# A change to a kernel

A Trainium2 kernel in raw Bass for eight cores. Each change is traced through the code before it is run; then its result is given, and at the end why.

## The inputs

From the reference program:

~~~python
kernel_name = 'mk_seq_postln_d1_jaxref_1024_c1c411'
~~~

The reference program's inputs, by name, type and shape, before any split over the cores:

~~~text
L0_attn_hidden_states: float32 [4, 4096, 1024]
L0_attn_Wq: float32 [256, 1024]
L0_attn_Wk: float32 [256, 1024]
L0_attn_Wv: float32 [1024, 1024]
L0_attn_Wo: float32 [1024, 1024]
L0_attn_gamma: float32 [16]
L0_attn_beta: float32 [16]
L0_ffn_Wp1: float32 [1024, 128]
L0_ffn_bp1: float32 [128]
L0_ffn_Wp2: float32 [128, 8]
L0_ffn_bp2: float32 [8]
L0_ffn_W1: float32 [8, 1024, 2048]
L0_ffn_b1: float32 [8, 2048]
L0_ffn_W2: float32 [8, 2048, 1024]
L0_ffn_b2: float32 [8, 1024]
L0_ffn_Wo: float32 [1024, 1024]
L0_ffn_bo: float32 [1024]
~~~

## The kernel

This version passes the check below. Parts that the changes do not touch are left out, as marked.

~~~python
import numpy as np
import concourse.bass as bass
import concourse.mybir as mybir
from concourse.bass_utils import run_bass_kernel_spmd
from contextlib import ExitStack
F32 = mybir.dt.float32
BF16 = mybir.dt.bfloat16
I32 = mybir.dt.int32
AF = mybir.ActivationFunctionType
ALU = mybir.AluOpType
AX = mybir.AxisListType
B, T, D = 4, 4096, 1024
H, FD, HD = 16, 16, 64
F = 2048
E = 8
NAV = 128
EPS_LN = 1e-5
EPS_Z = 1e-10
NO = 16
NX = 6
VW = 65
POS = [4 * ((c // 2) % 4) + 2 * (c // 8) + c % 2 for c in range(H)]
HEAD = [POS.index(p) for p in range(H)]
# ... lines 24 to 26 left out
T_ORDER = [("kq", 0), ("qfT", 0), ("qfT", 1), ("kq", 1), ("rt", 0)]
for _i in range(NO):
    T_ORDER += [("kq", _i + 2)] if _i + 2 < NO else []
    T_ORDER += [("oT", _i)]
    T_ORDER += [("qfT", 2 * _i + 2)] if _i + 1 < NO else []
    T_ORDER += [("rt", {1: 2, 2: 4, 3: 6}[_i])] if _i in (1, 2, 3) else []
    T_ORDER += [("qfT", 2 * _i + 3)] if _i + 1 < NO else []
    T_ORDER += [("rt", {0: 1, 1: 3, 2: 5}[_i])] if _i in (0, 1, 2) else []
    T_ORDER += [("x1T", _i - 12)] if _i >= 12 else []
T_AT = {u: n for n, u in enumerate(T_ORDER)}
NT = len(T_ORDER)
def p_o(i, half):
    return half if i == 0 else 3 * i + 1 + half
def p_wo(i):
    return 3 * i + 6 if i < NO - 1 else 49
def p_out(i):
    return 50 + i
def g_h(st, ft):
    return 28 * st + ft
def g_x1T(st, tc):
    return 28 * st + 16 + tc
def g_r(st, dt):
    return 28 * st + (20 if st < 3 else 16) + dt
SEMS = ("iota setup cst wo wo2_0 wo2_1 qf_last one wkc wqc qk_ps v_ps st_ps sq var std cr v kf pre pre8 stot "
        "sfree qf8 eo eoz xlb t_ps t s_ps s p_ps p qf mask var1 std1 rstd1 x1 wp rt1 rt2 rt3 rt4 rt5 idx bias "
        "w2 g_ps g bo xb var2 std2 y st0 st1 m0 wk0 wk1 wk2 wk3 wq0 wq1 wq2 wq3 wv0 wv1 wv2 wv3 "
        "x0 x1b x2 x3 x4 x5 xr0 xr1 xr2 w1").split()
def build_nc():
    nc = bass.Bass("TRN2", target_bir_lowering=False)
    d = {}
    for name, shape in [
        ("xo", [NO, 128, 1024]), ("xw", [NO, 128, 1024]), ("xres", [T // 2, D]), ("xl", [128, 8]),
        ("cmask", [1, 1]), ("wq", [128, 2048]), ("wk", [128, 2048]), ("wv", [128, 8192]), ("wo", [128, 8192]),
        ("gamma", [1, FD]), ("beta", [1, FD]),
        ("wp1", [128, 1024]), ("bp1", [128, 1]), ("wp2", [NAV, E]), ("bp2", [1, E]),
        ("W1", [E * 1024, F]), ("W2", [E * F, D]), ("b1", [E * 128, 16]), ("b2", [E * 128, 8]),
        ("wo2", [128, 8192]), ("bo", [1, D]),
    ]:
        d[name] = nc.dram_tensor(name, shape, F32, kind="ExternalInput").ap()
    out_h = nc.dram_tensor("out", [T // 2, D], F32, kind="ExternalOutput").ap()
    with ExitStack() as stack:
        en = stack.enter_context
        WP = en(nc.sbuf_tensor("wproj", [128, 18432], BF16))
        WO = en(nc.sbuf_tensor("wo_h", [128, 8192], BF16))
        VX = en(nc.sbuf_tensor("vx", [128, NO * 1040], BF16))
        XN = en(nc.sbuf_tensor("xn", [128, NO * 768], BF16))
        PRE = en(nc.sbuf_tensor("pre", [128, NO * 1300], BF16))
        FQ = en(nc.sbuf_tensor("feat", [128, 2 * 2176], BF16))
        QFT = en(nc.sbuf_tensor("qfT", [128, 2 * 2048], BF16))
        KQ = en(nc.sbuf_tensor("kq", [128, 2 * 896], BF16))
        ATT = en(nc.sbuf_tensor("att", [128, 2 * 2048], BF16))
        XR = en(nc.sbuf_tensor("xr", [128, 3 * 1024], F32))
        OSB = en(nc.sbuf_tensor("osb", [128, 2 * 1024], BF16))
        OT0 = en(nc.sbuf_tensor("oT", [128, 1024], BF16))
        X1T = en(nc.sbuf_tensor("x1T", [128, 4096], BF16))
        CF = en(nc.sbuf_tensor("cf", [128, C_N], F32))
        ident = en(nc.sbuf_tensor("ident", [128, 128], BF16))
        one = en(nc.sbuf_tensor("one", [128, 1], BF16))
        io = en(nc.sbuf_tensor("io", [128, 48], I32))
        tmp = en(nc.sbuf_tensor("tmp", [128, 64], F32))
        st = en(nc.sbuf_tensor("st", [128, 128], F32))
        rtf = en(nc.sbuf_tensor("rtf", [128, 256], F32))
        rtb = en(nc.sbuf_tensor("rtb", [128, 48], BF16))
        idx = en(nc.sbuf_tensor("idx", [128, 32], I32))
        p01 = en(nc.psum_tensor("p01", [128, 1024], F32))
        p23 = en(nc.psum_tensor("p23", [128, 1024], F32))
        p45 = en(nc.psum_tensor("p45", [128, 1024], F32))
        p67 = en(nc.psum_tensor("p67", [128, 1024], F32))
        s = {nm: en(nc.semaphore("s_" + nm)) for nm in SEMS}
        blk = en(nc.Block())
        wqk3 = WP[:, 0:4096].rearrange("p (k n) -> p k n", n=512)
        wv3 = WP[:, 4096:12288].rearrange("p (k n) -> p k n", n=1024)
        xt = [WP[:, 12288 + 1024 * i:12288 + 1024 * (i + 1)] for i in range(NX)]
        W1E = WP[:, 0:16384]
        HSB = WO
# ... lines 102 to 104 left out
        OT = [OT0[:], XN[:, 9728:10752]]
        xe = [XN[:, 10752 + 512 * i:10752 + 512 * (i + 1)] for i in range(2)]
        qx = [XN[:, 8960 + 384 * i:8960 + 384 * (i + 1)] for i in range(2)]
        pre = [PRE[:, 1300 * i:1300 * (i + 1)] for i in range(NO)]
        wstage = [PRE[:, 0:4096].bitcast(F32), PRE[:, 4096:8192].bitcast(F32)]
        W2E = PRE[:, 0:16384]
        WO2 = XN[:, 0:8192]
        RT = XN[:, 8192:12288]
        kf = [FQ[:, 2176 * i:2176 * (i + 1)] for i in range(2)]
        XB = FQ[:, 0:4096].bitcast(F32)
        soth = QFT[:, 0:2600].bitcast(F32)
        YO = QFT[:, 0:4096].bitcast(F32)
        sqb = ATT[:, 0:1024].bitcast(F32)
        crb = ATT[:, 1024:2048].bitcast(F32)
        cgb = ATT[:, 2048:2560]
        qfl = XR[0:1, 2048:3072].bitcast(BF16)
        WP1 = WP[:, 16384:18432].bitcast(F32)
        qfl8 = OSB[0:1, 0:128]
        xnl = OSB[0:1, 128:512]
        stf = X1T[:, 0:2600].bitcast(F32)
        STOT = X1T[:, 2600:3900]
        olast = OSB[0:1, 1024:2048]
        iod = X1T[:, 0:256].bitcast(I32)
        att = [ATT[:, 2048 * i:2048 * (i + 1)] for i in range(2)]
        BO = OSB[:, 0:2048].bitcast(F32)
        xr = [XR[:, 1024 * i:1024 * (i + 1)] for i in range(3)]
        kT = [KQ[:, 896 * i:896 * i + 256] for i in range(2)]
        qeo = [KQ[:, 896 * i + 256:896 * i + 768] for i in range(2)]
        qf8T = [KQ[:, 896 * i + 768:896 * i + 896] for i in range(2)]
        gam = CF[:, C_GB:C_GB + 16]
        bet = CF[:, C_GB + 16:C_GB + 32]
        mask8 = CF[:, C_M8:C_M8 + 260]
        onesf = CF[:, C_ONE:C_ONE + 128]
        qkb = [p23[:, 512:1024], p45[:, 0:512]]
        vb = [p45[:, 512:1024], p67[:, 0:512], p67[:, 512:1024]]
        sthi = p23[:, 0:390]
        pp = [p01, p23]
        sb = [p45[:, 0:512], p45[:, 512:1024]]
        tb = [p67[:, 0:512], p67[:, 512:1024]]
        gb = sb + tb
        xsem = [s[n] for n in ("x0", "x1b", "x2", "x3", "x4", "x5")]
        def stcol(pos):
            return p01[:, (pos // 7) * 512 + (pos % 7) * 65:][:, 0:65] if pos < 14 else sthi[:, (pos - 14) * 65:][:, 0:65]
        def window(a, off, dims):
            return bass.AP(a.tensor, a.offset + off, [[a.ap[0][0], a.ap[0][1]]] + dims)
        @blk.gpsimd
        def _(eng):
# ... lines 152 to 156 left out
            def load_x(ci):
                if ci >= NX:
                    eng.wait_ge(s["v_ps"], 2 * (ci - NX) + 2)
                src = d["xo"][ci] if ci < NO else d["xw"][ci - NO]
                eng.dma_start(xt[ci % NX], src).then_inc(xsem[ci % NX], 16)
            def own_rows(j):
                eng.wait_ge(s["pre"], j + 1)
                if j == 0:
                    eng.wait_ge(s["setup"], 1)
                eng.tensor_tensor(pre[j][:, 1040:1300], pre[j][:, 1040:1300], mask8, ALU.mult).then_inc(s["pre8"], 1)
            eng.memset(XN[:, 10752:11776], 0.0).then_inc(s["eoz"], 1)
            load_x(0)
# ... lines 169 to 179 left out
            def even_odd(i):
                x4 = xe[i % 2].rearrange("p (b a g f) -> p b a g f", a=2, g=8, f=16)
                q4 = xn[i][:, 0:256].rearrange("p (b g f) -> p b g f", g=8, f=16)
                if i >= 2:
                    eng.wait_ge(s["t_ps"], T_AT["kq", i - 2] + 1)
                if i == 0:
                    eng.wait_ge(s["kf"], 2 * NO)
                for a in range(2):
                    ins = eng.tensor_copy(x4[:, :, a, a::2, :], q4[:, :, a::2, :])
                ins.then_inc(s["eo"], 1)
            def masks(i, u0):
                for u in (u0, u0 + 1):
                    eng.wait_ge(s["s"], 4 * i + u + 1)
                    a4 = att[i % 2][:, 512 * u:512 * (u + 1)]
                    eng.affine_select(a4, a4, pattern=[[0, 4], [1, 128]], compare_op=ALU.is_ge, fill=0.0,
                                      base=0, channel_multiplier=-1).then_inc(s["mask"], 1)
            def load_w1(k):
                eng.indirect_dma_start(W1E[:, 2048 * k:2048 * (k + 1)], None, d["W1"],
                                       bass.IndirectOffsetOnAxis(ap=idx[:, k:k + 1], axis=0)).then_inc(s["w1"], 16)
            def load_w2(f):
                eng.wait_ge(s["p_ps"], p_o((2048 * (f + 1) - 1) // 2600, 1) + 1)
                eng.indirect_dma_start(W2E[:, 1024 * f:1024 * (f + 1)], None, d["W2"],
                                       bass.IndirectOffsetOnAxis(ap=idx[:, 8 + f:9 + f], axis=0)).then_inc(s["w2"], 16)
            eng.wait_ge(s["eoz"], 1)
            even_odd(0)
# ... lines 205 to 208 left out
            for i in range(NO):
# ... lines 210 to 214 left out
                if i == 4:
                    eng.wait_ge(s["idx"], 1)
                    eng.indirect_dma_start(CF[:, C_B1:C_B1 + 16], None, d["b1"],
                                           bass.IndirectOffsetOnAxis(ap=idx[:, 24:25], axis=0)).then_inc(s["bias"], 16)
                    eng.indirect_dma_start(CF[:, C_B2:C_B2 + 8], None, d["b2"],
                                           bass.IndirectOffsetOnAxis(ap=idx[:, 24:25], axis=0)).then_inc(s["bias"], 16)
                if 4 <= i < 8:
                    load_w1(2 * i - 8)
                    load_w1(2 * i - 7)
                if i in (9, 10, 11, 12):
                    for f in range(3 * (i - 9), 3 * (i - 9) + 3):
                        load_w2(f)
                if i == 13:
                    for f in range(12, 14):
                        load_w2(f)
                if i == 14:
                    for f in range(14, 16):
                        load_w2(f)
                    eng.wait_ge(s["t_ps"], T_AT["kq", 10] + 1)
                    eng.dma_start(WO2[:, 0:4096], d["wo2"][:, 0:4096]).then_inc(s["wo2_0"], 16)
                    eng.dma_start(WO2[:, 4096:8192], d["wo2"][:, 4096:8192]).then_inc(s["wo2_1"], 16)
            eng.wait_ge(s["bo"], 1)
            for i in range(NO):
                eng.wait_ge(s["x1"], i + 1)
                if i >= 2:
                    eng.wait_ge(s["var2"], i - 1)
                eng.tensor_tensor(XB[:, 1024 * (i % 2):1024 * (i % 2 + 1)], vx[i][:, 0:1024], BO,
                                  ALU.add).then_inc(s["xb"], 1)
        @blk.sync
        def _(eng):
            for j in range(4):
                eng.dma_start(wstage[0][:, 512 * j:512 * (j + 1)],
                              d["wk"][:, 512 * j:512 * (j + 1)]).then_inc(s["wk%d" % j], 16)
            for off, nm, n in ((C_GB, "gamma", 16), (C_GB + 16, "beta", 16), (C_M, "cmask", 1), (C_BP2, "bp2", 8)):
                eng.dma_start(CF[:, off:off + n], d[nm].broadcast_to([128, n])).then_inc(s["cst"], 16)
            for off, nm, n in ((C_XL, "xl", 8), (C_WP2, "wp2", 8), (C_BP1, "bp1", 1)):
                eng.dma_start(CF[:, off:off + n], d[nm]).then_inc(s["cst"], 16)
            for j in range(4):
                eng.dma_start(wstage[1][:, 512 * j:512 * (j + 1)],
                              d["wq"][:, 512 * j:512 * (j + 1)]).then_inc(s["wq%d" % j], 16)
            eng.wait_ge(s["v_ps"], 4 * NO)
            eng.dma_start(WP1, d["wp1"]).then_inc(s["wp"], 16)
            for i in range(NO):
                if i == 2:
                    eng.wait_ge(s["t_ps"], T_AT["rt", 0] + 1)
                if i >= 3:
                    eng.wait_ge(s["x1"], i - 2)
                eng.dma_start(xr[i % 3], d["xres"][128 * i:128 * (i + 1), :]).then_inc(s["xr%d" % (i % 3)], 16)
            eng.wait_ge(s["t_ps"], T_AT["oT", NO - 1] + 1)
            eng.dma_start(BO, d["bo"].broadcast_to([128, D])).then_inc(s["m0"], 16)
            for i in range(NO):
                eng.wait_ge(s["y"], i + 1)
                eng.dma_start(out_h[128 * i:128 * (i + 1), :],
                              YO[:, 1024 * (i % 2):1024 * (i % 2 + 1)]).then_inc(s["st%d" % (i % 2)], 16)
            eng.wait_ge(s["st0"], 8 * 16)
            eng.wait_ge(s["st1"], 8 * 16)
        @blk.tensor
        def _(eng):
            def project(ci):
                x = xt[ci % NX]
                eng.wait_ge(xsem[ci % NX], 16 * (ci // NX + 1))
                if ci == 0:
                    eng.wait_ge(s["wkc"], 4)
                if ci == NO:
                    eng.wait_ge(s["wqc"], 4)
                if ci >= 2:
                    eng.wait_ge(s["cr"], ci - 1)
                c0 = 256 if ci < NO else 0
                for k in range(8):
                    ins = eng.matmul(qkb[ci % 2][:, c0:512], x[:, 128 * k:128 * (k + 1)], wqk3[:, k, c0:512],
                                     start=(k == 0), stop=(k == 7))
# ... lines 286 to 325 left out
            def tuse(name, i):
                n = T_AT[name, i]
                if n >= 2:
                    eng.wait_ge(s["t"], n - 1)
                return tb[n % 2]
            def kq(i):
                t = tuse("kq", i).bitcast(BF16)
                eng.wait_ge(s["qf8"], i + 1)
                eng.wait_ge(s["eo"], i + 1)
                for b in range(2):
                    eng.transpose(t[:, 128 * b:128 * (b + 1)], xn[i][:, 256 + 128 * b:384 + 128 * b], ident[:])
                for b in range(4):
                    eng.transpose(t[:, 256 + 128 * b:384 + 128 * b], xe[i % 2][:, 128 * b:128 * (b + 1)], ident[:])
                eng.transpose(t[:, 768:896], kf[i % 2][:, 2048:2176], ident[:]).then_inc(s["t_ps"], 1)
            def qfT(i, half):
                t = tuse("qfT", 2 * i + half).bitcast(BF16)
                eng.wait_ge(s["qf"], i + 1)
                for p in range(8):
                    c = HEAD[8 * half + p]
                    ins = eng.transpose(t[:, 128 * p:128 * (p + 1)], kf[i % 2][:, 128 * c:128 * (c + 1)], ident[:])
                ins.then_inc(s["t_ps"], 1)
            def scores(i, u):
                n = 4 * i + u
                if u == 0:
                    eng.wait_ge(s["t"], T_AT["kq", i] + 1)
                if n >= 2:
                    eng.wait_ge(s["s"], n - 1)
                for b in range(2):
                    ins = eng.matmul(sb[n % 2][:, 256 * b:256 * (b + 1)], kT[i % 2][32 * u:32 * (u + 1), 128 * b:128 * (b + 1)],
                                     qeo[i % 2][32 * u:32 * (u + 1), 256 * b:256 * (b + 1)], start=True, stop=True,
                                     skip_group_check=True, tile_position=(32 * u, 0))
                ins.then_inc(s["s_ps"], 1)
            def output(i, half):
# ... lines 359 to 361 left out
                else:
                    eng.wait_ge(s["sfree"], 1)
                eng.wait_ge(s["t"], T_AT["qfT", 2 * i + half] + 1)
                if half == 0:
                    eng.wait_ge(s["pre8"], i + 1)
# ... lines 367 to 384 left out
                ins.then_inc(s["p_ps"], 1)
            def oT(i):
                t = tuse("oT", i).bitcast(BF16)
                eng.wait_ge(s["p"], p_o(i, 1) + 1)
                for k in range(8):
                    ins = eng.transpose(t[:, 128 * k:128 * (k + 1)], OSB[:, 1024 * (i % 2) + 128 * k:1024 * (i % 2) + 128 * (k + 1)],
                                        ident[:])
                ins.then_inc(s["t_ps"], 1)
            def wo(i, w):
                n = p_wo(i)
                if w == 0:
                    eng.wait_ge(s["p"], n - 1)
                    eng.wait_ge(s["t"], T_AT["oT", i] + 1)
                for k in range(8):
                    ins = eng.matmul(pp[n % 2][:, 512 * w:512 * (w + 1)], OT[i % 2][:, 128 * k:128 * (k + 1)],
                                     WO[:, 1024 * k + 512 * w:1024 * k + 512 * (w + 1)], start=(k == 0), stop=(k == 7))
                if w == 1:
                    ins.then_inc(s["p_ps"], 1)
            def x1T(t, i):
                eng.wait_ge(s["x1"], i + 1)
                for k in range(8):
                    ins = eng.transpose(t[:, 128 * k:128 * (k + 1)], vx[i][:, 128 * k:128 * (k + 1)], ident[:])
                return ins
            def router(n):
                if n == 0:
                    t = tuse("rt", 0)
                    eng.wait_ge(s["qf_last"], 1)
                    for c in range(17):
                        src = qfl[:, 128 * c:128 * (c + 1)] if c < 16 else qfl8
                        ins = eng.matmul(t[:, c:c + 1], src, one[0:1, 0:1], start=True, stop=True)
                    ins.then_inc(s["t_ps"], 1)
                    return
                t = tuse("rt", n)
                if n == 1:
                    eng.wait_ge(s["p"], 4)
                    for k in range(8):
                        ins = eng.matmul(t[:, k:k + 1], olast[:, 128 * k:128 * (k + 1)], one[0:1, 0:1], start=True, stop=True)
                elif n == 2:
                    eng.wait_ge(s["t"], T_AT["rt", 1] + 1)
                    for m in range(8):
                        for k in range(8):
                            ins = eng.matmul(t[:, m:m + 1], WO[:, 1024 * k + 128 * m:1024 * k + 128 * (m + 1)],
                                             rtb[:, 32 + k:33 + k], start=(k == 0), stop=(k == 7))
                elif n == 3:
                    eng.wait_ge(s["rt1"], 1)
                    ins = eng.matmul(t[:, 0:1], onesf, rtf[:, 16:17], start=True, stop=True)
                elif n == 4:
                    eng.wait_ge(s["rt2"], 1)
                    ins = eng.matmul(t[:, 0:1], onesf, rtf[:, 34:35], start=True, stop=True)
                elif n == 5:
                    eng.wait_ge(s["rt3"], 1)
                    for k in range(8):
                        ins = eng.matmul(t[:, 0:1], WP1[:, 128 * k:128 * (k + 1)], rtf[:, 40 + k:41 + k],
                                         start=(k == 0), stop=(k == 7))
                else:
                    eng.wait_ge(s["t"], T_AT["rt", 5] + 1)
                    ins = eng.matmul(t[:, 0:8], rtf[:, 64:192], CF[:, C_WP2:C_WP2 + 8], start=True, stop=True)
                ins.then_inc(s["t_ps"], 1)
            def router_out(half):
                if half == 0:
                    eng.wait_ge(s["stot"], 1)
                    eng.wait_ge(s["t"], T_AT["rt", 0] + 1)
                eng.wait_ge(s["p"], half + 1)
                bank = pp[half]
# ... lines 449 to 470 left out
            for i in range(NO):
# ... lines 472 to 496 left out
                if i >= 12:
                    x1T(tuse("x1T", i - 12).bitcast(BF16), i - 12).then_inc(s["t_ps"], 1)
            wo(NO - 1, 0)
            wo(NO - 1, 1)
            x1t3 = X1T[:].rearrange("p (k t) -> p k t", t=512)
            def guse(n):
                if n >= 4:
                    eng.wait_ge(s["g"], n - 3)
                return gb[n % 4]
# ... lines 506 to 508 left out
            for sc in range(4):
                if sc > 0:
                    eng.wait_ge(s["g"], g_x1T(sc - 1, 3) + 1)
                for ft in range(16):
                    g = guse(g_h(sc, ft))
                    for k in range(8):
                        ins = eng.matmul(g, W1E[:, 2048 * k + 128 * ft:2048 * k + 128 * (ft + 1)], x1t3[:, k, :],
                                         start=(k == 0), stop=(k == 7))
                    ins.then_inc(s["g_ps"], 1)
                if sc < 3:
                    for tc in range(4):
                        g = guse(g_x1T(sc, tc))
                        x1T(g.bitcast(BF16), 4 * sc + 4 + tc).then_inc(s["g_ps"], 1)
                if sc == 0:
                    eng.wait_ge(s["w2"], 16 * 16)
                for dt in range(8):
                    g = guse(g_r(sc, dt))
                    for f in range(16):
                        if dt == 0:
                            eng.wait_ge(s["g"], g_h(sc, f) + 1)
                        ins = eng.matmul(g, W2E[:, 1024 * f + 128 * dt:1024 * f + 128 * (dt + 1)], HSB[:, 512 * f:512 * (f + 1)],
                                         start=(f == 0), stop=(f == 15))
                    ins.then_inc(s["g_ps"], 1)
                for tc in range(4):
                    n = p_out(4 * sc + tc)
                    eng.wait_ge(s["p"], n - 1)
                    for w in range(2):
                        for k in range(8):
                            if sc == 0 and tc == 0 and w == 0 and k % 4 == 0:
                                eng.wait_ge(s["wo2_%d" % (k // 4)], 16)
                            if tc == 0 and w == 0:
                                eng.wait_ge(s["g"], g_r(sc, k) + 1)
                            ins = eng.matmul(pp[n % 2][:, 512 * w:512 * (w + 1)], RT[:, 512 * k + 128 * tc:512 * k + 128 * (tc + 1)],
                                             WO2[:, 1024 * k + 512 * w:1024 * k + 512 * (w + 1)], start=(k == 0), stop=(k == 7))
                    ins.then_inc(s["p_ps"], 1)
        @blk.scalar
        def _(eng):
            def project(ci):
# ... lines 547 to 560 left out
                eng.activation(tmp[:, c0 // 16:32], st[:, 32 + c0 // 16:64], AF.Sqrt, bias=CF[:, C_EPS:C_EPS + 1],
                               scale=1.0 / 16).then_inc(s["std"], 1)
            def prefix(j):
                eng.wait_ge(s["st_ps"], NO + j)
# ... lines 565 to 573 left out
                eng.activation(pre[j][:, 0:910].rearrange("p (a n) -> p a n", n=455), lo, AF.Identity, scale=sc)
                eng.activation(pre[j][:, 910:1300], sthi, AF.Identity, scale=sc).then_inc(s["pre"], 1)
            eng.wait_ge(s["setup"], 1)
            for ci in range(2 * NO):
# ... lines 578 to 584 left out
            eng.activation(tmp[0:1, 0:16], st[0:1, 32:48], AF.Sqrt, bias=CF[0:1, C_EPS:C_EPS + 1],
                           scale=1.0 / 16).then_inc(s["std"], 1)
            def tuse(name, i):
                n = T_AT[name, i]
                eng.wait_ge(s["t_ps"], n + 1)
                return tb[n % 2]
            def kq(i):
                t = tuse("kq", i).bitcast(BF16)
                if i >= 2:
                    eng.wait_ge(s["p_ps"], p_o(i - 2, 1) + 1)
                eng.copy(KQ[:, 896 * (i % 2):896 * (i % 2 + 1)], t[:, 0:896]).then_inc(s["t"], 1)
            def qfT(i, half):
                t = tuse("qfT", 2 * i + half).bitcast(BF16)
                if i == 0:
                    eng.wait_ge(s["sfree"], 1)
                if i >= 2:
                    eng.wait_ge(s["p_ps"], p_o(i - 2, half) + 1)
                eng.copy(QFT[:, 2048 * (i % 2) + 1024 * half:2048 * (i % 2) + 1024 * (half + 1)], t).then_inc(s["t"], 1)
            def scores(i, u):
                n = 4 * i + u
                eng.wait_ge(s["s_ps"], n + 1)
                if i >= 2:
                    eng.wait_ge(s["p_ps"], p_o(i - 2, u // 2) + 1)
                eng.activation(att[i % 2][:, 512 * u:512 * (u + 1)], sb[n % 2], AF.Square, scale=0.25).then_inc(s["s"], 1)
            def oT(i):
                t = tuse("oT", i).bitcast(BF16)
                if i >= 2:
                    eng.wait_ge(s["p_ps"], p_wo(i - 2) + 1)
                eng.copy(OT[i % 2], t).then_inc(s["t"], 1)
            def x1T(t, tc):
                return eng.copy(X1T[:].rearrange("p (k t) -> p k t", t=512)[:, :, 128 * tc:128 * (tc + 1)],
                                t.rearrange("p (k t) -> p k t", t=128))
            def std1(i):
                eng.wait_ge(s["var1"], i + 1)
                o = 8 * (i % 2)
                eng.activation(st[:, o + 2:o + 3], st[:, o + 1:o + 2], AF.Sqrt, bias=CF[:, C_EPS:C_EPS + 1],
                               scale=1.0).then_inc(s["std1"], 1)
            def norm1(i):
                o = 8 * (i % 2)
                eng.wait_ge(s["rstd1"], i + 1)
                eng.activation(vx[i][:, 0:1024], xr[i % 3], AF.Identity, bias=st[:, o + 4:o + 5],
                               scale=st[:, o + 3:o + 4]).then_inc(s["x1"], 1)
            def router(n):
                t = tuse("rt", n)
                if n == 0:
                    eng.copy(rtb[:, 8:25], t[:, 0:17]).then_inc(s["t"], 1)
                elif n == 1:
                    eng.copy(rtb[:, 32:40], t[:, 0:8]).then_inc(s["t"], 1)
                elif n == 2:
                    eng.copy(rtf[:, 0:8], t[:, 0:8]).then_inc(s["t"], 1)
                elif n == 3:
                    eng.activation(rtf[:, 17:18], t[:, 0:1], AF.Copy, bias=0.0, scale=1.0 / D).then_inc(s["t"], 1)
                elif n == 4:
                    eng.activation(rtf[:, 35:36], t[:, 0:1], AF.Sqrt, bias=CF[:, C_EPS:C_EPS + 1],
                                   scale=1.0 / D).then_inc(s["t"], 1)
                elif n == 5:
                    eng.activation(rtf[:, 64:192], t[:, 0:1].broadcast_to([128, 128]), AF.Gelu,
                                   bias=CF[:, C_BP1:C_BP1 + 1]).then_inc(s["t"], 1)
                else:
                    eng.copy(rtf[:, 200:208], t[:, 0:8]).then_inc(s["t"], 1)
# ... lines 645 to 653 left out
            for i in range(NO):
                if i + 2 < NO:
                    kq(i + 2)
                if i + 1 < NO:
                    scores(i + 1, 0)
                    scores(i + 1, 1)
                if i >= 3:
                    norm1(i - 3)
                oT(i)
                if i + 1 < NO:
                    qfT(i + 1, 0)
                    scores(i + 1, 2)
                    scores(i + 1, 3)
                if i >= 2:
                    std1(i - 2)
                if i in (1, 2, 3):
                    router(2 * i)
                if i + 1 < NO:
                    qfT(i + 1, 1)
                if i in (0, 1, 2):
                    router(2 * i + 1)
                if i >= 12:
                    x1T(tuse("x1T", i - 12).bitcast(BF16), i - 12).then_inc(s["t"], 1)
            norm1(NO - 3)
            std1(NO - 2)
            norm1(NO - 2)
            std1(NO - 1)
            norm1(NO - 1)
            def gwait(n):
                eng.wait_ge(s["g_ps"], n + 1)
                return gb[n % 4]
            eng.wait_ge(s["m0"], 16)
            eng.activation(BO, BO, AF.Copy, bias=0.0, scale=0.15).then_inc(s["bo"], 1)
            eng.wait_ge(s["bias"], 32)
            for sc in range(4):
                for ft in range(16):
                    g = gwait(g_h(sc, ft))
                    if sc == 0 and ft == 0:
                        eng.wait_ge(s["p_ps"], p_wo(NO - 1) + 1)
                    eng.activation(HSB[:, 512 * ft:512 * (ft + 1)], g, AF.Gelu,
                                   bias=CF[:, C_B1 + ft:C_B1 + ft + 1]).then_inc(s["g"], 1)
                if sc < 3:
                    for tc in range(4):
                        x1T(gwait(g_x1T(sc, tc)).bitcast(BF16), tc).then_inc(s["g"], 1)
                for dt in range(8):
                    g = gwait(g_r(sc, dt))
                    eng.activation(RT[:, 512 * dt:512 * (dt + 1)], g, AF.Identity,
                                   bias=CF[:, C_B2 + dt:C_B2 + dt + 1]).then_inc(s["g"], 1)
                for tc in range(4):
                    n = 4 * sc + tc
                    o = 8 * (n % 2)
                    eng.wait_ge(s["var2"], n + 1)
                    eng.activation(st[:, o + 2:o + 3], st[:, o + 1:o + 2], AF.Sqrt, bias=CF[:, C_EPS4:C_EPS4 + 1],
                                   scale=1.0).then_inc(s["std2"], 1)
        @blk.vector
        def _(eng):
            eng.wait_ge(s["iota"], 1)
            eng.tensor_scalar(ident[:], iod, 0, None, ALU.is_equal)
            eng.memset(one[:], 1.0)
            eng.memset(onesf, 1.0)
            eng.memset(CF[:, C_EPS:C_EPS + 1], EPS_LN)
            eng.memset(CF[:, C_EPS4:C_EPS4 + 1], EPS_LN / 4)
            eng.memset(VX[:].rearrange("p (h c) -> p h c", c=VW)[:, :, 64:65], 1.0).then_inc(s["one"], 1)
            eng.tensor_scalar(CF[:, C_SC:C_SC + 1], io[:, 0:1], 16, None, ALU.is_ge)
            eng.tensor_copy(CF[:, C_E8:C_E8 + 8], io[:, 40:48])
            eng.tensor_scalar(tmp[:, 0:16], io[:, 0:16], 0, None, ALU.is_ge)
            eng.tensor_scalar(tmp[:, 16:32], io[:, 0:16], 8, None, ALU.is_ge)
            eng.tensor_scalar(tmp[:, 32:48], io[:, 0:16], 16, None, ALU.is_ge)
            eng.drain()
            eng.tensor_tensor(tmp[:, 16:32], tmp[:, 0:16], tmp[:, 16:32], ALU.subtract)
            eng.tensor_tensor(tmp[:, 32:48], tmp[:, 0:16], tmp[:, 32:48], ALU.subtract)
            eng.drain()
            eng.reduce_sum(tmp[:, 48:52].unsqueeze(2), tmp[:, 16:32].rearrange("p (u j) -> p j u", j=4), axis=AX.X)
            eng.reduce_sum(CF[:, C_ME:C_ME + 1], tmp[:, 32:48].rearrange("p (u j) -> p j u", j=4)[:, 0, :], axis=AX.X)
            eng.tensor_scalar(CF[:, C_MO:C_MO + 1], CF[:, C_SC:C_SC + 1], -1.0, 2.0, ALU.mult, ALU.add)
            eng.tensor_scalar(CF[:, C_SC:C_SC + 1], CF[:, C_SC:C_SC + 1], 1.0 / 16, 1.0 / 16, ALU.mult, ALU.add)
            eng.drain()
            eng.tensor_scalar(tmp[:, 48:52], tmp[:, 48:52], CF[:, C_MO:C_MO + 1], None, ALU.mult)
            eng.drain()
            eng.tensor_copy(mask8.rearrange("p (j c) -> p j c", c=65), tmp[:, 48:52].unsqueeze(2).broadcast_to([128, 4, 65]))
            eng.tensor_scalar(CF[:, C_MO:C_MO + 1], CF[:, C_ME:C_ME + 1], -1.0, 1.0, ALU.mult, ALU.add)
            eng.drain().then_inc(s["setup"], 1)
            def center(src, c0, j, done):
                w3 = src[:, 512 * j:512 * (j + 1)].rearrange("p (g f) -> p g f", f=16)
                eng.reduce_sum(st[:, 96:128].unsqueeze(2), w3, axis=AX.X)
                eng.drain()
                eng.tensor_scalar(st[:, 64:96], st[:, 96:128], 1.0 / 16, None, ALU.mult)
                eng.drain()
                eng.tensor_tensor(wqk3[:, 2 * j:2 * j + 2, c0:c0 + 256].rearrange("p k (h f) -> p k h f", f=16),
                                  w3.rearrange("p (k h) f -> p k h f", k=2),
                                  st[:, 64:96].rearrange("p (k h) -> p k h", k=2).unsqueeze(3).broadcast_to([128, 2, 16, 16]),
                                  ALU.subtract).then_inc(done, 1)
            for j in range(4):
                eng.wait_ge(s["wk%d" % j], 16)
# ... lines 748 to 751 left out
            def var(ci, P, c0, c1):
                g0, g1 = c0 // 16, c1 // 16
                eng.wait_ge(s["sq"], ci + 1)
                if ci >= 1:
                    eng.wait_ge(s["std"], ci)
                eng.reduce_sum(st[0:P, 32 + g0:32 + g1].unsqueeze(2),
                               sqb[0:P, c0:c1].rearrange("p (g f) -> p g f", f=16), axis=AX.X).then_inc(s["var"], 1)
            def scale(ci, P, c0, c1):
                g0, g1 = c0 // 16, c1 // 16
                n = g1 - g0
# ... lines 762 to 764 left out
                eng.tensor_tensor(crb[0:P, c0:c1].rearrange("p (g f) -> p g f", f=16),
                                  qkb[ci % 2][0:P, c0:c1].rearrange("p (g f) -> p g f", f=16),
                                  tmp[0:P, 32 + g0:32 + g1].unsqueeze(2).broadcast_to([P, n, 16]),
                                  ALU.mult).then_inc(s["cr"], 1)
                eng.drain()
                eng.tensor_tensor(cgb[0:P, c0:c1].rearrange("p (g f) -> p g f", f=16),
# ... lines 771 to 773 left out
            def shift(dst, P, c0, c1):
                eng.tensor_tensor(dst, cgb[0:P, c0:c1].rearrange("p (g f) -> p g f", f=16),
                                  bet[0:P].unsqueeze(1).broadcast_to([P, 16, 16]), ALU.add)
            def wrap(x):
                x3 = x.rearrange("p (g f) -> p g f", f=24)
                eng.drain()
                eng.tensor_copy(x3[:, :, 16:24], x3[:, :, 0:8])
                eng.drain()
            def small_features(dst8, x):
                for b in range(2):
                    ins = eng.tensor_tensor(window(dst8, 16 * b, [[32, 4], [8, 2], [1, 8]]),
                                            window(x, 192 * b, [[48, 4], [24, 2], [1, 8]]),
                                            window(x, 192 * b + 8, [[48, 4], [24, 2], [1, 8]]), ALU.mult)
                return ins
            def main_features(dst, x):
                return eng.tensor_tensor(dst.rearrange("p (h d i) -> p h d i", d=8, i=16),
                                         window(x, 0, [[24, 16], [0, 8], [1, 16]]),
                                         window(x, 0, [[24, 16], [1, 8], [1, 16]]), ALU.mult)
            def key_features(ci):
                k3 = kx[ci % 2].rearrange("p (g f) -> p g f", f=24)[:, :, 0:16]
                shift(k3, 128, 256, 512)
                if ci >= NO:
                    shift(xn[ci - NO][:, 0:256].rearrange("p (g f) -> p g f", f=16), 128, 0, 256)
                wrap(kx[ci % 2])
                if ci >= NO:
                    eng.tensor_copy(xn[ci - NO][:, 256:512].rearrange("p (g f) -> p g f", f=16), k3)
                if ci >= 2:
                    eng.wait_ge(s["st_ps"], ci - 1)
                small_features(kf[ci % 2][:, 2048:2176], kx[ci % 2])
                main_features(kf[ci % 2][:, 0:2048], kx[ci % 2]).then_inc(s["kf"], 1)
# ... lines 804 to 813 left out
            def query_small(i):
                if i >= 2:
                    eng.wait_ge(s["t_ps"], T_AT["kq", i - 2] + 1)
                eng.tensor_copy(qx[i % 2].rearrange("p (g f) -> p g f", f=24)[:, :, 0:16],
                                xn[i][:, 0:256].rearrange("p (g f) -> p g f", f=16))
                wrap(qx[i % 2])
                small_features(kf[i % 2][:, 2048:2176], qx[i % 2]).then_inc(s["qf8"], 1)
            def query_features(i):
                if i >= 2:
                    eng.wait_ge(s["t_ps"], T_AT["qfT", 2 * (i - 2) + 1] + 1)
                main_features(kf[i % 2][:, 0:2048], qx[i % 2]).then_inc(s["qf"], 1)
            eng.wait_ge(s["st_ps"], 2 * NO - 1)
# ... lines 826 to 846 left out
            eng.drain()
            eng.tensor_tensor(STOT[:, 1040:1300], STOT[:, 1040:1300], mask8, ALU.mult).then_inc(s["stot"], 1)
            def divide(bank, P, dst, n):
                o4 = bank[0:P].rearrange("p (a n) -> p a n", n=512)[:, :, 0:260].rearrange("p a (j c) -> p a j c", c=65)
                z4 = tmp[0:P, 0:8].rearrange("p (a j) -> p a j", j=4).unsqueeze(3)
                r4 = tmp[0:P, 8:16].rearrange("p (a j) -> p a j", j=4).unsqueeze(3)
                eng.wait_ge(s["p_ps"], n + 1)
                eng.tensor_scalar(z4, o4[:, :, :, 64:65], EPS_Z, None, ALU.add)
                eng.drain()
                eng.reciprocal(r4, z4)
                eng.drain()
                eng.tensor_tensor(dst.rearrange("p (a j c) -> p a j c", j=4, c=64), o4[:, :, :, 0:64],
                                  r4.broadcast_to([P, 2, 4, 64]), ALU.mult).then_inc(s["p"], 1)
                eng.drain()
            def residual(i):
                n = p_wo(i)
                y = xr[i % 3]
                eng.wait_ge(s["p_ps"], n + 1)
                eng.wait_ge(s["xr%d" % (i % 3)], 16 * (i // 3 + 1))
                eng.tensor_tensor(y, y, pp[n % 2][:], ALU.add).then_inc(s["p"], 1)
            def var1(i):
                o = 8 * (i % 2)
                y = xr[i % 3]
                eng.bn_stats(st[:, 16:22], y[:, 0:512])
                eng.bn_stats(st[:, 22:28], y[:, 512:1024])
                eng.drain()
                if i >= 2:
                    eng.wait_ge(s["x1"], i - 1)
                eng.bn_aggr(st[:, o:o + 2], st[:, 16:28]).then_inc(s["var1"], 1)
            def rstd1(i):
                o = 8 * (i % 2)
                eng.wait_ge(s["std1"], i + 1)
                eng.reciprocal(st[:, o + 3:o + 4], st[:, o + 2:o + 3])
                eng.drain()
                eng.scalar_tensor_tensor(st[:, o + 4:o + 5], st[:, o:o + 1], -1.0, st[:, o + 3:o + 4],
                                         ALU.mult, ALU.mult).then_inc(s["rstd1"], 1)
            def router(n):
                if n == 2:
                    eng.wait_ge(s["t"], T_AT["rt", 2] + 1)
                    eng.tensor_tensor(rtf[:, 8:16], rtf[:, 0:8], CF[:, C_XL:C_XL + 8], ALU.add)
                    eng.drain()
                    eng.reduce_sum(rtf[:, 16:17], rtf[:, 8:16], axis=AX.X).then_inc(s["rt1"], 1)
                elif n == 3:
                    eng.wait_ge(s["t"], T_AT["rt", 3] + 1)
                    eng.tensor_scalar(rtf[:, 18:26], rtf[:, 8:16], rtf[:, 17:18], None, ALU.subtract)
                    eng.drain()
                    eng.tensor_tensor(rtf[:, 26:34], rtf[:, 18:26], rtf[:, 18:26], ALU.mult)
                    eng.drain()
                    eng.reduce_sum(rtf[:, 34:35], rtf[:, 26:34], axis=AX.X).then_inc(s["rt2"], 1)
                elif n == 4:
                    eng.wait_ge(s["t"], T_AT["rt", 4] + 1)
                    eng.wait_ge(s["wp"], 16)
                    eng.reciprocal(rtf[:, 36:37], rtf[:, 35:36])
                    eng.drain()
                    eng.tensor_scalar(rtf[:, 40:48], rtf[:, 18:26], rtf[:, 36:37], None, ALU.mult).then_inc(s["rt3"], 1)
                else:
                    eng.wait_ge(s["t"], T_AT["rt", 6] + 1)
                    eng.tensor_tensor(rtf[:, 208:216], rtf[:, 200:208], CF[:, C_BP2:C_BP2 + 8], ALU.add)
                    eng.drain()
                    eng.tensor_reduce(rtf[:, 216:217], rtf[:, 208:216], axis=AX.X, op=ALU.max)
                    eng.drain()
                    eng.tensor_scalar(rtf[:, 224:232], rtf[:, 208:216], rtf[:, 216:217], None, ALU.is_ge)
                    eng.drain()
                    eng.scalar_tensor_tensor(rtf[:, 232:240], rtf[:, 224:232], -8.0, CF[:, C_E8:C_E8 + 8], ALU.mult, ALU.add)
                    eng.drain()
                    eng.tensor_reduce(rtf[:, 217:218], rtf[:, 232:240], axis=AX.X, op=ALU.min)
                    eng.drain()
                    eng.tensor_scalar(rtf[:, 218:219], rtf[:, 217:218], 1024.0, None, ALU.mult)
                    eng.tensor_scalar(rtf[:, 219:220], rtf[:, 217:218], 2048.0, None, ALU.mult)
                    eng.tensor_scalar(rtf[:, 220:221], rtf[:, 217:218], 128.0, None, ALU.mult)
                    eng.drain()
                    eng.tensor_scalar(idx[:, 0:8], io[:, 16:24], rtf[:, 218:219], None, ALU.add)
                    eng.tensor_scalar(idx[:, 8:24], io[:, 24:40], rtf[:, 219:220], None, ALU.add)
                    eng.tensor_scalar(idx[:, 24:25], io[:, 0:1], rtf[:, 220:221], None, ALU.add)
                    eng.drain().then_inc(s["idx"], 1)
            for i in range(NO):
                if i >= 3:
                    rstd1(i - 3)
                if i >= 2:
                    residual(i - 2)
                for half in range(2):
                    divide(pp[p_o(i, half) % 2], 128, OSB[:, 1024 * (i % 2) + 512 * half:1024 * (i % 2) + 512 * (half + 1)],
                           p_o(i, half))
                if i == 0:
                    divide(pp[0], 1, olast[:, 0:512], 2)
                    divide(pp[1], 1, olast[:, 512:1024], 3)
                if i + 2 < NO:
                    query_features(i + 2)
                if i == 2:
                    router(3)
                if i >= 2:
                    var1(i - 2)
                if i in (1, 2, 3):
                    router(2 * i)
                if i + 3 < NO:
                    query_small(i + 3)
            rstd1(NO - 3)
            for i in (NO - 2, NO - 1):
                residual(i)
                eng.drain()
                var1(i)
                rstd1(i)
            for i in range(NO):
                o = 8 * (i % 2)
                y = xr[i % 3]
                n = p_out(i)
                if i == 0:
                    eng.wait_ge(s["x1"], NO)
                eng.wait_ge(s["p_ps"], n + 1)
                eng.wait_ge(s["xb"], i + 1)
                eng.scalar_tensor_tensor(y, pp[n % 2][:], 0.15, XB[:, 1024 * (i % 2):1024 * (i % 2 + 1)],
                                         ALU.mult, ALU.add).then_inc(s["p"], 1)
                eng.drain()
                eng.bn_stats(st[:, 16:22], y[:, 0:512])
                eng.bn_stats(st[:, 22:28], y[:, 512:1024])
                eng.drain()
                eng.bn_aggr(st[:, o:o + 2], st[:, 16:28]).then_inc(s["var2"], 1)
                eng.wait_ge(s["std2"], i + 1)
                eng.reciprocal(st[:, o + 3:o + 4], st[:, o + 2:o + 3])
                eng.drain()
                if i >= 2:
                    eng.wait_ge(s["st%d" % (i % 2)], 16 * (i // 2))
                eng.tensor_scalar(YO[:, 1024 * (i % 2):1024 * (i % 2 + 1)], y, st[:, o:o + 1], st[:, o + 3:o + 4],
                                  ALU.subtract, ALU.mult).then_inc(s["y"], 1)
    return nc
_NC_CACHE = []
def kernel(**inputs):
    X = np.asarray(inputs["L0_attn_hidden_states"], dtype=np.float32)
    Wq = np.asarray(inputs["L0_attn_Wq"], dtype=np.float32)
    Wk = np.asarray(inputs["L0_attn_Wk"], dtype=np.float32)
    Wv = np.asarray(inputs["L0_attn_Wv"], dtype=np.float32)
    Wo = np.asarray(inputs["L0_attn_Wo"], dtype=np.float32)
    gamma = np.asarray(inputs["L0_attn_gamma"], dtype=np.float32)
    beta = np.asarray(inputs["L0_attn_beta"], dtype=np.float32)
    Wp1 = np.asarray(inputs["L0_ffn_Wp1"], dtype=np.float32)
    bp1 = np.asarray(inputs["L0_ffn_bp1"], dtype=np.float32)
    Wp2 = np.asarray(inputs["L0_ffn_Wp2"], dtype=np.float32)
    bp2 = np.asarray(inputs["L0_ffn_bp2"], dtype=np.float32)
    W1 = np.asarray(inputs["L0_ffn_W1"], dtype=np.float32)
    b1 = np.asarray(inputs["L0_ffn_b1"], dtype=np.float32)
    W2 = np.asarray(inputs["L0_ffn_W2"], dtype=np.float32)
    b2 = np.asarray(inputs["L0_ffn_b2"], dtype=np.float32)
    Wo2 = np.asarray(inputs["L0_ffn_Wo"], dtype=np.float32)
    bo = np.asarray(inputs["L0_ffn_bo"], dtype=np.float32)
    def rows(w):
        return np.ascontiguousarray(w.reshape(8, 128, -1).transpose(1, 0, 2).reshape(128, -1))
    wv = Wv.reshape(H, HD, D)[HEAD].reshape(H * HD, D)
    wo = Wo.T.reshape(H, HD, D)[HEAD].reshape(H * HD, D)
    shared = dict(
        wq=rows(Wq.T), wk=rows(Wk.T), wv=rows(wv.T), wo=rows(wo),
        gamma=gamma.reshape(1, FD), beta=beta.reshape(1, FD),
        wp1=rows(Wp1), bp1=bp1.reshape(NAV, 1), wp2=Wp2, bp2=bp2.reshape(1, E),
        W1=np.ascontiguousarray(W1.reshape(E, 8, 128, F).transpose(0, 2, 1, 3).reshape(E * 1024, F)),
        W2=np.ascontiguousarray(W2.reshape(E, 16, 128, D).transpose(0, 2, 1, 3).reshape(E * F, D)),
        b1=np.ascontiguousarray(b1.reshape(E, 16, 128).transpose(0, 2, 1).reshape(E * 128, 16)),
        b2=np.ascontiguousarray(b2.reshape(E, 8, 128).transpose(0, 2, 1).reshape(E * 128, 8)),
        wo2=rows(Wo2), bo=bo.reshape(1, D),
    )
    def chunks(x):
        return np.ascontiguousarray(x.reshape(NO, 128, 8, 128).transpose(0, 3, 2, 1).reshape(NO, 128, 1024))
    in_maps = []
    for c in range(8):
        b, hf = c // 2, c % 2
        own = X[b, hf * (T // 2):(hf + 1) * (T // 2)]
        other = X[b, (1 - hf) * (T // 2):(2 - hf) * (T // 2)]
        m = dict(shared)
        m["xo"] = chunks(other)
        m["xw"] = chunks(own)
        m["xres"] = np.ascontiguousarray(own)
        m["xl"] = np.ascontiguousarray(X[b, T - 1].reshape(8, 128).T)
        m["cmask"] = np.full((1, 1), hf, dtype=np.float32)
        in_maps.append(m)
    if not _NC_CACHE:
        _NC_CACHE.append(build_nc())
    nc = _NC_CACHE[0]
    res = run_bass_kernel_spmd(nc, in_maps, core_ids=list(range(8)))
    outp = np.empty((B, T, D), dtype=np.float32)
    for c in range(8):
        b, hf = c // 2, c % 2
        outp[b, hf * (T // 2):(hf + 1) * (T // 2)] = res.results[c]["out"]
    return outp
~~~

## The check

Each version is built for the chip and then run in the instruction-level simulator with its race detector on. The run must end, and the outputs must be finite and agree with the reference within bounds. A version can fail by a data race, a semaphore race, a deadlock, NaN or inf, wrong values, a read of memory that it has not written, or a refusal by the build. The simulator fills memory that was never written with NaN and refuses most reads of bytes that still belong to an earlier tile. The race detector takes semaphore waits and drains, with what follows from them, as order. Queue order serves between TensorE's matmuls and transposes, except in the row-tile case below; on another engine it does not order a compute instruction's write after an earlier compute instruction's read, whatever the distance. It also counts as data races, when nothing orders them, two engines on one PSUM bank and 32-partition quadrant, reads included; two matmuls from different row tiles of one tiling mode into one bank and quadrant; and two Pool instructions in which different Q7 cores both read or both write the same 16 partitions, the cores being counted from each operand's start partition. A wait on an engine's compute instruction covers its earlier compute instructions. Most reads of SBUF or PSUM bytes last written under another tensor's name are refused, padding included.

## Change 1, to the kernel above

~~~diff
--- before.py
+++ after.py
@@ -49,7 +49,7 @@
     return 28 * st + (20 if st < 3 else 16) + dt
 SEMS = ("iota setup cst wo wo2_0 wo2_1 qf_last one wkc wqc qk_ps v_ps st_ps sq var std cr v kf pre pre8 stot "
         "sfree qf8 eo eoz xlb t_ps t s_ps s p_ps p qf mask var1 std1 rstd1 x1 wp rt1 rt2 rt3 rt4 rt5 idx bias "
-        "w2 g_ps g bo xb var2 std2 y st0 st1 m0 wk0 wk1 wk2 wk3 wq0 wq1 wq2 wq3 wv0 wv1 wv2 wv3 "
+        "w2 g_ps g bo xb var2 std2 rstd2 y st0 st1 m0 wk0 wk1 wk2 wk3 wq0 wq1 wq2 wq3 wv0 wv1 wv2 wv3 "
         "x0 x1b x2 x3 x4 x5 xr0 xr1 xr2 w1").split()
 def build_nc():
     nc = bass.Bass("TRN2", target_bir_lowering=False)
@@ -126,7 +126,7 @@
         olast = OSB[0:1, 1024:2048]
         iod = X1T[:, 0:256].bitcast(I32)
         att = [ATT[:, 2048 * i:2048 * (i + 1)] for i in range(2)]
-        BO = OSB[:, 0:2048].bitcast(F32)
+        BO = WP[:, 16384:18432].bitcast(F32)
         xr = [XR[:, 1024 * i:1024 * (i + 1)] for i in range(3)]
         kT = [KQ[:, 896 * i:896 * i + 256] for i in range(2)]
         qeo = [KQ[:, 896 * i + 256:896 * i + 768] for i in range(2)]
@@ -234,6 +234,7 @@
                     eng.dma_start(WO2[:, 0:4096], d["wo2"][:, 0:4096]).then_inc(s["wo2_0"], 16)
                     eng.dma_start(WO2[:, 4096:8192], d["wo2"][:, 4096:8192]).then_inc(s["wo2_1"], 16)
             eng.wait_ge(s["bo"], 1)
+            eng.wait_ge(s["t_ps"], T_AT["qfT", 2 * NO - 1] + 1)
             for i in range(NO):
                 eng.wait_ge(s["x1"], i + 1)
                 if i >= 2:
@@ -257,11 +258,12 @@
             for i in range(NO):
                 if i == 2:
                     eng.wait_ge(s["t_ps"], T_AT["rt", 0] + 1)
+                if i == 6:
+                    eng.wait_ge(s["t_ps"], T_AT["rt", 5] + 1)
+                    eng.dma_start(BO, d["bo"].broadcast_to([128, D])).then_inc(s["m0"], 16)
                 if i >= 3:
                     eng.wait_ge(s["x1"], i - 2)
                 eng.dma_start(xr[i % 3], d["xres"][128 * i:128 * (i + 1), :]).then_inc(s["xr%d" % (i % 3)], 16)
-            eng.wait_ge(s["t_ps"], T_AT["oT", NO - 1] + 1)
-            eng.dma_start(BO, d["bo"].broadcast_to([128, D])).then_inc(s["m0"], 16)
             for i in range(NO):
                 eng.wait_ge(s["y"], i + 1)
                 eng.dma_start(out_h[128 * i:128 * (i + 1), :],
@@ -675,15 +677,9 @@
                 if i >= 12:
                     x1T(tuse("x1T", i - 12).bitcast(BF16), i - 12).then_inc(s["t"], 1)
             norm1(NO - 3)
-            std1(NO - 2)
-            norm1(NO - 2)
-            std1(NO - 1)
-            norm1(NO - 1)
             def gwait(n):
                 eng.wait_ge(s["g_ps"], n + 1)
                 return gb[n % 4]
-            eng.wait_ge(s["m0"], 16)
-            eng.activation(BO, BO, AF.Copy, bias=0.0, scale=0.15).then_inc(s["bo"], 1)
             eng.wait_ge(s["bias"], 32)
             for sc in range(4):
                 for ft in range(16):
@@ -692,6 +688,11 @@
                         eng.wait_ge(s["p_ps"], p_wo(NO - 1) + 1)
                     eng.activation(HSB[:, 512 * ft:512 * (ft + 1)], g, AF.Gelu,
                                    bias=CF[:, C_B1 + ft:C_B1 + ft + 1]).then_inc(s["g"], 1)
+                    if sc == 0 and ft == 3:
+                        std1(NO - 2)
+                        std1(NO - 1)
+                        norm1(NO - 2)
+                        norm1(NO - 1)
                 if sc < 3:
                     for tc in range(4):
                         x1T(gwait(g_x1T(sc, tc)).bitcast(BF16), tc).then_inc(s["g"], 1)
@@ -699,12 +700,16 @@
                     g = gwait(g_r(sc, dt))
                     eng.activation(RT[:, 512 * dt:512 * (dt + 1)], g, AF.Identity,
                                    bias=CF[:, C_B2 + dt:C_B2 + dt + 1]).then_inc(s["g"], 1)
-                for tc in range(4):
-                    n = 4 * sc + tc
+                for n in range(4 * sc - 1 if sc > 0 else 0, 4 * sc + 3 if sc < 3 else NO):
                     o = 8 * (n % 2)
                     eng.wait_ge(s["var2"], n + 1)
                     eng.activation(st[:, o + 2:o + 3], st[:, o + 1:o + 2], AF.Sqrt, bias=CF[:, C_EPS4:C_EPS4 + 1],
                                    scale=1.0).then_inc(s["std2"], 1)
+                    if n >= 2:
+                        eng.wait_ge(s["st%d" % (n % 2)], 16 * (n // 2))
+                    eng.wait_ge(s["rstd2"], n + 1)
+                    eng.activation(YO[:, 1024 * (n % 2):1024 * (n % 2 + 1)], xr[n % 3], AF.Identity,
+                                   bias=st[:, o + 4:o + 5], scale=st[:, o + 3:o + 4]).then_inc(s["y"], 1)
         @blk.vector
         def _(eng):
             eng.wait_ge(s["iota"], 1)
@@ -920,8 +925,6 @@
                     eng.tensor_scalar(idx[:, 24:25], io[:, 0:1], rtf[:, 220:221], None, ALU.add)
                     eng.drain().then_inc(s["idx"], 1)
             for i in range(NO):
-                if i >= 3:
-                    rstd1(i - 3)
                 if i >= 2:
                     residual(i - 2)
                 for half in range(2):
@@ -930,8 +933,13 @@
                 if i == 0:
                     divide(pp[0], 1, olast[:, 0:512], 2)
                     divide(pp[1], 1, olast[:, 512:1024], 3)
+                if i >= 3:
+                    rstd1(i - 3)
                 if i + 2 < NO:
                     query_features(i + 2)
+                if i == 10:
+                    eng.wait_ge(s["m0"], 16)
+                    eng.tensor_scalar(BO, BO, 0.15, None, ALU.mult).then_inc(s["bo"], 1)
                 if i == 2:
                     router(3)
                 if i >= 2:
@@ -945,13 +953,25 @@
                 residual(i)
                 eng.drain()
                 var1(i)
-                rstd1(i)
+            rstd1(NO - 2)
+            rstd1(NO - 1)
+            def rstd2(n):
+                o = 8 * (n % 2)
+                eng.wait_ge(s["std2"], n + 1)
+                eng.reciprocal(st[:, o + 3:o + 4], st[:, o + 2:o + 3])
+                eng.drain()
+                eng.scalar_tensor_tensor(st[:, o + 4:o + 5], st[:, o:o + 1], -1.0, st[:, o + 3:o + 4],
+                                         ALU.mult, ALU.mult).then_inc(s["rstd2"], 1)
             for i in range(NO):
                 o = 8 * (i % 2)
                 y = xr[i % 3]
                 n = p_out(i)
                 if i == 0:
                     eng.wait_ge(s["x1"], NO)
+                elif i % 4 == 0:
+                    rstd2(i - 1)
+                if i >= 3:
+                    eng.wait_ge(s["y"], i - 2)
                 eng.wait_ge(s["p_ps"], n + 1)
                 eng.wait_ge(s["xb"], i + 1)
                 eng.scalar_tensor_tensor(y, pp[n % 2][:], 0.15, XB[:, 1024 * (i % 2):1024 * (i % 2 + 1)],
@@ -960,14 +980,11 @@
                 eng.bn_stats(st[:, 16:22], y[:, 0:512])
                 eng.bn_stats(st[:, 22:28], y[:, 512:1024])
                 eng.drain()
+                if i >= 2:
+                    eng.wait_ge(s["y"], i - 1)
                 eng.bn_aggr(st[:, o:o + 2], st[:, 16:28]).then_inc(s["var2"], 1)
-                eng.wait_ge(s["std2"], i + 1)
-                eng.reciprocal(st[:, o + 3:o + 4], st[:, o + 2:o + 3])
-                eng.drain()
-                if i >= 2:
-                    eng.wait_ge(s["st%d" % (i % 2)], 16 * (i // 2))
-                eng.tensor_scalar(YO[:, 1024 * (i % 2):1024 * (i % 2 + 1)], y, st[:, o:o + 1], st[:, o + 3:o + 4],
-                                  ALU.subtract, ALU.mult).then_inc(s["y"], 1)
+                if i % 4 < 3 or i == NO - 1:
+                    rstd2(i)
     return nc
 _NC_CACHE = []
 def kernel(**inputs):
~~~

### Trace

1. Hunks in order.
 - SEMS gains `rstd2`.
 - `BO` moves from OSB to `WP[:, 16384:18432]`, the bytes of `WP1`, `xt[4]` and `xt[5]`.
 - Pool gains a `t_ps` wait before the XB loop.
 - The SP load of BO moves to trip i == 6 of the xr loop, behind `rt` 5.
 - ACT loses the BO scaling and moves std1/norm1 of 14 and 15 behind Gelu ft == 3 of sc 0.
 - ACT's final loop gets shifted n ranges and now writes YO, incrementing `y`.
 - DVE moves `rstd1(i-3)` after the divides, scales BO at i == 10, and issues both last rstd1 after both var1.
 - DVE's final loop gets `rstd2`, waits on `y`, and no YO write.

2. Who else uses BO's new bytes? xt slots 4 and 5 end before `eng.wait_ge(s["v_ps"], 4 * NO)`, which precedes the WP1 load. The only printed reader of WP1 is PE router 5. SP waits `T_AT["rt", 5] + 1` before the BO DMA. The WP1 DMA is ordered earlier: DVE router(4) waits `wp` 16, then rt3, PE, t_ps. W1E ends at 16384, so it does not touch BO. All names are views of WP, so the writer's tensor name is right. Closed by the rt 5 wait.

3. Can the BO load stall? At SP i == 6, loads 0..5 are issued; load 5 needed x1 >= 3. rt 5 depends on DVE router(4) in trip 2, which needs wp and nothing from load 6. DVE waits m0 >= 16 in trip 10. Nothing before that needs the scaled BO. The tensor_scalar is in place, fp32 in SBUF, legal, and `bo` has one incrementer. Pool waits it. No cycle.

4. Pool now may write XB early: XB is `FQ[:, 0:4096]`, covering kf[0] and most of kf[1]. The removed chain (oT of 15 before BO) used to cover it. The last FQ reads are kq(15), queued in T_ORDER at _i = 13, and qfT 31 at _i = 14. The new wait is `T_AT["qfT", 2 * NO - 1] + 1`, after both. The last DVE write to kf precedes that transpose through `qf`. XB reuse for i >= 2 waits var2 >= i-1, i.e. bn_aggr(i-2), after the drained read of that XB half. Closed.

5. Does the DVE move of rstd1 deadlock? In trip i, ACT runs kq(i+2), scores(i+1,0..1), norm1(i-3), oT(i). norm1(i-3) now waits until DVE passes divide(i). Trip 3: divide(3) needs p_ps of outputs 10 and 11, whose printed waits need qfT 6 and 7 copied (ACT trip 2) and the pre8 count. att(3) comes from ACT trip 2. ACT's oT(3), next after norm1, itself waits on those divides through PE. PE's order inside the trip is left out, as is part of output, but T_ORDER puts oT(i) ahead of qfT 2i+2, and PE's scores(i+1,3) needs only scores(i+1,1), before norm1. Residual(i-2) still precedes the divides; its xr load i-2 needs x1 >= i-4, i.e. norm1(i-5). At trip 15: rstd1(12), and rstd1(13) after the loop. No cycle in the printed lines.

6. Hazards on st from that move: var1(i-2) writes the other parity from rstd1(i-3). The next bn_aggr on its parity waits x1 >= i-2, hence norm1(i-3). The shared st[16:28] is separated by the divides' drains. Clean.

7. Tail of LayerNorm 1. ACT: norm1(13), Gelu 0..3, std1(14), std1(15), norm1(14), norm1(15). Gelu 0 waits p_ps >= 50; wo(15) waits p >= 48, which divide 47 gives. h 0..3 have no printed need of x1 14 or 15; three lines before the sc loop are left out. PE x1T(0..3) needs x1 up to 4. DVE: residual(14), var1(14) (x1 >= 13), residual(15), var1(15) (x1 >= 14, norm1(13), already ahead of Gelu). Then rstd1(14) waits std1 >= 15. std1(15) needs var1 16, which needs no rstd1(14). So the pairing completes.

8. With rstd1 gone from between them, does bn_stats of 15 overwrite st[16:28] while bn_aggr of 14 reads? The loop keeps `eng.drain()` after residual(15), before var1(15). Ordered. `xr[0]` for 15 was loaded after x1 >= 13, so norm1(12) had read it.

9. PE from h 4 on: `guse(4)` needs g >= 1, given by ft 0. The inserted std1/norm1 add nothing to `g`, so g_h numbering holds. PE x1T(4..7) needs x1 at most 8.

10. ACT's final ranges: sc 0 gives 0..2, sc 1 gives 3..6, sc 2 gives 7..10, sc 3 gives 11..15. Sixteen values, once each. DVE rstd2: 0, 1, 2 at their own trips, 3 at the top of trip 4, then 4..6, 7 at 8, 8..10, 11 at 12, 12..15. Sequence in order on both sides.

11. First trips: DVE 0 waits x1 16, p_ps 51, xb 1; var2 = 1; waits std2 >= 1. ACT n = 0 gives it, waits rstd2 >= 1, writes YO, y = 1. Trip 3: y >= 1 before overwriting xr[0], which ACT n = 0 read; bn_aggr waits y >= 2, so st[8:13] of n = 1 is free. No rstd2(3) yet. Trip 4: rstd2(3) waits std2 >= 4, from ACT in sc 1. Does PE need DVE trip 4 to get there? Out tiles of sc 0 need p at most 52, from stt 1; sc 1's h and r need only g, and its x1T needs g and x1 at most 12. p_out(4) = 54 needs p >= 53, stt 2. So ACT reaches n = 3. Last: trip 15 waits y >= 13, then y >= 14, both issued before n = 15.

12. st columns: Sqrt writes st[o+2] after ACT waited rstd2 of n-2, hence after that reciprocal. Reciprocal n writes st[o+3] after y >= n-1, so YO n-2 had read scale and bias. DVE's own write-after-read on st[o], st[o+3], xr are split by drains in each trip. ACT reads xr[n%3] after var2 n+1, which covers stt n.

13. YO lies in QFT: PE's reads of it ended before the p_ps >= 50 that ACT waited. Reuse waits `st%d` at 16 * (n // 2). Two DMAs on one semaphore? The Trainium skill's DMA page warns that shared semaphores in flight mix counts. Store n is issued after y >= n+1, which ACT raised only after store n-2 reached full count. One in flight per semaphore.

14. Arithmetic: bias = -mean * rstd, scale = rstd, so x * rstd - mean * rstd equals the old subtract-then-multiply. BO still gets 0.15. Operands are fp32 SBUF and [P, 1] scalars, legal on ACT as the ScalarE page of the Trainium skill describes them.

15. Weighing: every moved access has a closing wait. The riskiest new access is Pool's earlier XB write over the feature buffer, closed by `T_AT["qfT", 2 * NO - 1] + 1`; next is stt reuse of xr, closed by `eng.wait_ge(s["y"], i - 2)`. The residual doubt is PE's unseen order. The forecast is a pass.

Verdict before the run: it passes the check (chance of passing: 89 in 100).

### Result

The version passed the check. It also gave the right result on a Trainium2 chip.

## Why change 1 passed

A near version failed with a data race:

~~~text
RaceCondition: Single-core race (core 0)
WRITE(feat) without proper synchronization with prior op READ(feat) which is PE instruction #2925, but this WRITE is only synchronized with PE instructions through #2916.
Prior Instruction I-4072 :  PE Matmult out=[dt.bfloat16@p67_set+1024:[[2048, 128], [1, 128]]] in=[dt.bfloat16@ident_set:[[128, 128], [1, 128]], dt.bfloat16@feat_set+2688:[[4352, 128], [1, 128]]] start_tensor_calc=True stop_tensor_calc=True is_transpose=True tile_size=(128, 128) tile_position=(0, 0) 
[cut]
~~~

From that version to this one:

~~~diff
--- before.py
+++ after.py
@@ -235,4 +235,5 @@
                     eng.dma_start(WO2[:, 4096:8192], d["wo2"][:, 4096:8192]).then_inc(s["wo2_1"], 16)
             eng.wait_ge(s["bo"], 1)
+            eng.wait_ge(s["t_ps"], T_AT["qfT", 2 * NO - 1] + 1)
             for i in range(NO):
                 eng.wait_ge(s["x1"], i + 1)
~~~

The version passes because the most exposed new access, Pool's write of `XB = FQ[:, 0:4096].bitcast(F32)` over the query features, waits for the last PE transposes that read them.

In the starting kernel, `bo` rose only after the BO load had waited on `T_AT["oT", NO - 1] + 1`, and oT 15 follows qfT 31 in T_ORDER. Moving the load to the xr loop and the scaling to DVE trip 10 removes that cover. The `x1` wait does not replace it: trips 0 and 1 need only x1 1 and 2.

The near version lacks only `eng.wait_ge(s["t_ps"], T_AT["qfT", 2 * NO - 1] + 1)`. Its message names a write to `feat` and PE read 2925, with synchronisation only through 2916. Column 2688 is 2176 + 4 * 128, head 4 of `kf[1]`. `HEAD[8]` is 4, and the output starts tb[1]. The read is therefore a first transpose of an odd chunk's second half, likely `qfT(15, 1)`, which has T_AT 71 and so bank 1. The unnamed write is likely XB trip 1, columns 2048 to 4095.

The message supplies the rule: a write needs synchronisation that reaches the earlier read on another engine. The near version on the chip: not run.

The trace in hindsight. The forecast was right. Step 4 decided it: it saw that the removed oT 15 chain "used to cover it", placed the last reads at kq 15 and qfT 31, and closed the write with the added wait. The near version's race confirms that step. Steps 5 and 7 rested partly on left-out lines: PE's order inside a trip, part of `output`, and three lines before the sc loop. The pass settles, for the checked program, step 15's doubt about PE's unseen order.

To carry over. When a load and its completion wait move earlier, list every buffer whose reuse that wait also protected, and look for a new wait reaching the last read of each; here the feature buffer under XB needed its own wait on qfT 31.
